# A change to a kernel

A Trainium2 kernel in raw Bass. Each change is traced through the code before it is run; then its result is given, and at the end why.

## The inputs

From the reference program:

~~~python
kernel_name = 'mk_decoder_postln_d1_seqx_r2_952c42'
~~~

The reference program's inputs, by name, type and shape:

~~~text
x: float32 [16, 512, 512]
ctx_1024: float32 [16, 512, 512]
L0_attn_Wqkv: float32 [1536, 512]
L0_attn_Wout: float32 [512, 512]
L0_attn_Wgate: float32 [512, 512]
L0_attn_bgate: float32 [512]
L0_attn_decay_param: float32 [16]
L0_ffn_w_gate: float32 [1536, 512]
L0_ffn_w_up: float32 [1536, 512]
L0_ffn_w_down: float32 [512, 1536]
~~~

## The kernel

This version passes the check below. Parts that the changes do not touch are left out, as marked.

~~~python
import math
import numpy as np
import concourse.bass as bass
from concourse import mybir
from contextlib import ExitStack
F32 = mybir.dt.float32
F32R = mybir.dt.float32r
I16 = mybir.dt.int16
U16 = mybir.dt.uint16
ALU = mybir.AluOpType
ACT = mybir.ActivationFunctionType
AX = mybir.AxisListType
P = 128
NB, T, HID = 16, 512, 512
NH = 16
INNER = 1536
KC = HID // P
TT = T // P
MT = INNER // P
# ... lines 20 to 25 left out
QMAX16 = 32767.0
# ... lines 27 to 35 left out
def wait(eng, sem, value):
    if isinstance(value, int) and value <= 0:
        return
    eng.wait_ge(sem, value)
# ... lines 40 to 51 left out
def prepare_weights(nc, w_attn, w_ffn, w_ffn_t, wah, wal):
    NA = 5
    AR = 3
    with ExitStack() as ctx:
        used = []
        ctx.callback(lambda: (nc.clear_and_free_semaphores(used), nc.all_engine_barrier()))
        def sb(name, shape, dt=F32):
            return ctx.enter_context(nc.sbuf_tensor(name, shape, dt))
        def sem(name):
            return phase_semaphore(nc, used, name)
# ... lines 62 to 70 left out
        turned = [ctx.enter_context(nc.psum_tensor(f"w_turned{i}", [P, WG, T], F32)) for i in range(2)]
        wa_in = [sem(f"wa_in{i}") for i in range(AR)]
        raw_in = [sem(f"w_raw_in{i}") for i in range(2)]
        stored = [sem(f"w_stored{i}") for i in range(2)]
# ... lines 75 to 143 left out
                def quantize(g, u):
                    dve.wait_ge(ratio_ready, g + 1)
                    dve.tensor_scalar(w_int[:, u], w_int[:, u], MAGIC, -MAGIC, ALU.add, ALU.add).then_inc(int_ready, 1)
                    dve.wait_ge(int_ready, g + 1)
                    wait(dve, turned_ready, g - 1)
                    dve.tensor_tensor(blocks(w_deq[:, u]), blocks(w_int[:, u]), per_block(blk_scale[:, u]),
                                      ALU.mult).then_inc(deq_ready, 1)
# ... lines 151 to 169 left out
                def turn(g, u):
                    pe.wait_ge(deq_ready, g + 1)
                    wait(pe, copied, g - 1)
                    for m in range(WG):
                        for k in range(KC):
                            mm = pe.transpose(turned[u][:, m, k * P:(k + 1) * P], w_deq[:, u, m, k * P:(k + 1) * P], ident[:])
                    mm.then_inc(turned_ready, 1)
# ... lines 177 to 207 left out
        def sb(name, shape, dt=F32):
            return ctx.enter_context(nc.sbuf_tensor(name, shape, dt))
        def sem(name):
            return phase_semaphore(nc, used, name)
# ... lines 212 to 269 left out
        oh_ready, ol_ready, diff_ready = sem("oh_ready"), sem("ol_ready"), sem("diff_ready")
        gate_ready, tanh_ready, gated, mixed = sem("gate_ready"), sem("tanh_ready"), sem("gated"), sem("mixed")
# ... lines 272 to 612 left out
                def product(out, stat, mov, between=None):
                    n = len(stat)
                    for k in range(n):
                        (sh, sl_), (mh, ml) = stat[k], mov[k]
                        pe.matmul(out, sh, mh, start=(k == 0), stop=False)
                        pe.matmul(out, sh, ml, start=False, stop=False)
                        if between:
                            between(k)
                        mm = pe.matmul(out, sl_, mh, start=False, stop=(k == n - 1))
                    return mm
# ... lines 623 to 717 left out
NCH = NB * 3
CH = 4 * T
QUICK = 2
GM = 4
NG = MT // GM
NS = 2 * NB
# ... lines 724 to 729 left out
def ffn_phase(nc, x2_dram, w_ffn_t, q_dram, up_dram, gate_dram, gs_dram, amax_x2, out):
    SILU_SURE = 0.28
    with ExitStack() as ctx:
        used = []
        ctx.callback(lambda: (nc.clear_and_free_semaphores(used), nc.all_engine_barrier()))
        def sb(name, shape, dt=F32):
            return ctx.enter_context(nc.sbuf_tensor(name, shape, dt))
        def sem(name):
            return phase_semaphore(nc, used, name)
# ... lines 739 to 741 left out
        raw = sb("ff_raw", [P, 3, CH])
        group = sb("ff_group", [P, 3, CH])
        q16 = sb("ff_q16", [P, 2, KC, T], I16)
        hi = sb("ff_hi", [P, 2, KC, T], F32R)
        lo = sb("ff_lo", [P, 2, KC, T], F32R)
# ... lines 747 to 759 stand in the diff
        packed_all = sb("ff_packed_all", [P, 1 + NCH * GM])
        scales = sb("ff_scales", [P, 12])
        gmag = sb("ff_gmag", [P, 1])
        top16 = sb("ff_top16", [P, 2], I16)
# ... lines 764 to 766 left out
        amax_o = sb("ff_amax_o", [P, 1])
        part_max = sb("ff_part_max", [P, 1])
        tmp = sb("ff_tmp", [P, 8])
        best = sb("ff_best", [P, 8])
        best_at = sb("ff_best_at", [P, 8], mybir.dt.uint32)
        go_through = sb("ff_go_through", [P, 1], mybir.dt.int32)
# ... lines 773 to 776 left out
        var_eps = sb("ff_var_eps", [P, TT])
# ... lines 778 to 783 stand in the diff
        s_x, inv_x, s_u, inv_u, s_g, inv_g, s_gs, inv_gs, gs_factor, s_o, inv_o, o_factor = (
# ... lines 785 to 791 left out
        stored = [sem(f"ff_stored{i}") for i in range(3)]
        gs_stored = [sem(f"ff_gs_stored{i}") for i in range(3)]
        consts, amax_all, scale_ready, tick_done = sem("ff_consts"), sem("ff_amax_all"), sem("ff_scale_ready"), sem("ff_tick_done")
        turned, q_ready, hi_ready, lo_ready = sem("ff_turned"), sem("ff_q_ready"), sem("ff_hi_ready"), sem("ff_lo_ready")
        out_ready, evacuated = sem("ff_out_ready"), sem("ff_evacuated")
# ... lines 797 to 804 stand in the diff
            sem("ff_a_in"), sem("ff_a_g16"), sem("ff_a_sig"), sem("ff_a_sr"), sem("ff_a_gs"), sem("ff_a_max"),
            sem("ff_a_taken"), sem("ff_gs_max_part"), sem("ff_gs_reduced"), sem("ff_gs_again"))
        b_in, b_g16, b_u16, b_sig, b_sr, b_gs, b_prod, b_max, b_taken, b_stored = (
            sem("ff_b_in"), sem("ff_b_g16"), sem("ff_b_u16"), sem("ff_b_sig"), sem("ff_b_sr"), sem("ff_b_gs"),
            sem("ff_b_prod"), sem("ff_b_max"), sem("ff_b_taken"), sem("ff_b_stored"))
        d_up_in = [sem(f"ff_d_up_in{i}") for i in range(3)]
        d_gs_in = [sem(f"ff_d_gs_in{i}") for i in range(3)]
        d_x2_in = [sem(f"ff_d_x2_in{i}") for i in range(2)]
        d_stored = [sem(f"ff_d_stored{i}") for i in range(2)]
        up16_ready, o_known, o16_ready, oh_ready, ol_ready = (
            sem("ff_up16_ready"), sem("ff_o_known"), sem("ff_o16_ready"), sem("ff_oh_ready"), sem("ff_ol_ready"))
# ... lines 816 to 825 left out
        with nc.Block() as block:
            @block.sync
            def _(sp):
# ... lines 829 to 831 left out
                def load_weights(i):
                    wait(sp, wl_ready, i - 1)
                    at = (NG + i, i - NG, i)[i // NG]
                    sp.dma_start(w_stage[:, i % 2], w_ffn_t[at]).then_inc(w_in[i % 2], 16)
                def store_q(b, par):
                    sp.wait_ge(q_ready, KC * (b + 1))
                    sp.dma_start(q_dram[:, b], q16[:, par]).then_inc(q_stored[par], 16)
# ... lines 839 to 842 left out
                def gate_step(b, par, ahead, loads=True):
                    for g in range(NG):
                        sp.wait_ge(evacuated, GM * (NG * b + g + 1))
                        sp.dma_start(gate_dram[NG * b + g], group[:, g]).then_inc(stored[g], 16)
                        if g == 1 and ahead:
                            store_q(b + 1, 1 - par)
                            if loads:
                                load_x2(b + 2, par)
                def load_gate(b, g):
                    sp.dma_start(raw[:, g], gate_dram[NG * b + g]).then_inc(raw_in[g], 16)
                def up_step(b, par, ahead):
                    if ahead:
                        load_q(b + 1, 1 - par, 16 * (NB // 2))
                    for g in range(NG):
                        t = NG * b + g
                        if ahead:
                            sp.wait_ge(sr_ready, t + 1)
                            load_gate(b + 1, g)
                        sp.wait_ge(gs_ready, t + 1)
# ... lines 862 to 874 stand in the diff
                    for u in range(2):
                        gate_step(2 * i + 1 + u, (1 + u) % 2, True)
                gate_step(NB - 3, 1, True)
                gate_step(NB - 2, 0, True, False)
# ... lines 879 to 888 left out
                load_weights(7)
# ... lines 890 to 892 left out
                up_step(NB - 1, 1, False)
# ... lines 894 to 906 stand in the diff
                    with sp.Fori(0, NCH - 1) as t:
                        sp.wait_ge(a_gs, t + 1)
                        sp.dma_start(group[:, 0], gate_dram[t + 1]).then_inc(a_in, 16)
                    sp.wait_ge(gs_again, 1)
                    sp.dma_start(group[:, 0], gate_dram[0]).then_inc(b_in, 16)
                    sp.dma_start(group[:, 1], up_dram[0]).then_inc(b_in, 16)
                    with sp.Fori(0, NCH - 1) as t:
                        sp.wait_ge(b_gs, t + 1)
                        sp.dma_start(gs_chunks[t], gs16[:, 0]).then_inc(b_stored, 16)
                        sp.wait_ge(b_taken, t + 2)
                        sp.dma_start(group[:, 0], gate_dram[t + 1]).then_inc(b_in, 16)
                        sp.dma_start(group[:, 1], up_dram[t + 1]).then_inc(b_in, 16)
                    sp.wait_ge(b_gs, NCH)
# ... lines 920 to 935 stand in the diff
                sp.wait_ge(o_reduced, 1)
                def down_loads(b, par, k, ahead):
                    if k is not None:
                        sp.wait_ge(d_stored[par], 16 * k)
                    sp.dma_start(x2_res[:, par], x2_dram[b]).then_inc(d_x2_in[par], 16)
                    if ahead:
                        for g in range(NG):
# ... lines 943 to 949 stand in the diff
                with sp.Fori(1, NB // 2 - 1) as i:
# ... lines 951 to 957 left out
            def _(pool):
# ... lines 959 to 982 left out
                with pool.Fori(0, (NB - 2) // 2) as i:
                    for u in range(2):
                        up_step(2 * i + 1 + u, (1 + u) % 2, True)
                up_step(NB - 1, 1, False)
                pool.wait_ge(packed_ready, 2)
                pool.partition_all_reduce(packed_all[:], packed[:], P, bass.bass_isa.ReduceOp.max).then_inc(all_ready, 1)
                every = all_needed(pool)
                with pool.If(every > 0):
                    pool.wait_ge(gs_max_part, 1)
# ... lines 992 to 1003 stand in the diff
                    pool.wait_ge(ve_ready, b + 1)
# ... lines 1005 to 1013 stand in the diff
                    for u in range(2):
                        for g in range(NG):
                            round_up(2 * i + u, u, g)
# ... lines 1017 to 1021 left out
            def _(act):
                def weights_high(i):
                    act.wait_ge(w_in[i % 2], 16 * (i // 2 + 1))
# ... lines 1025 to 1036 stand in the diff
                    act.wait_ge(q_in[par], 16 * (b // 2 + 1) if isinstance(b, int) else 16 * ((b - par) >> 1) + 16)
                    for c in range(KC):
                        act.activation(hi[:, par, c], q16[:, par, c], ACT.Copy).then_inc(hi_ready, 1)
                def evacuate(s, par, g, tiles):
                    for m in tiles:
                        n = MT * s + GM * g + m
                        act.wait_ge(out_ready, n + 1)
                        act.activation(group[:, g, m * T:(m + 1) * T], out_ps[(GM * g + m) % 6][:], ACT.Copy,
                                       scale=s_x).then_inc(evacuated, 1)
                def gate_step(b, par, ahead, first=False):
                    for g in range(NG):
# ... lines 1048 to 1058 stand in the diff
                    if not (first and g < 2):
                        act.wait_ge(gs_ready, t - 1)
                    act.activation(g16[:, (NG * par + g) % 2], raw[:, g], ACT.Copy, scale=inv_g).then_inc(g16_ready, 1)
                def gate_chunk_sigmoid(b, par, g):
# ... lines 1063 to 1111 stand in the diff
                gate_chunk_sigmoid(0, 0, 0)
# ... lines 1113 to 1118 left out
                with act.If(every > 0):
# ... lines 1120 to 1127 left out
                    with act.Fori(0, NCH) as t:
                        act.wait_ge(b_in, 32 * t + 32)
                        act.activation(g16[:, 1], group[:, 1], ACT.Copy, scale=inv_u).then_inc(b_u16, 1)
# ... lines 1131 to 1137 stand in the diff
                    for j in range(TT):
                        cols = slice(j * HID, (j + 1) * HID)
                        act.activation(x2_res[:, par, cols], x2_res[:, par, cols], ACT.Identity, scale=rstd[:, j:j + 1],
# ... lines 1141 to 1149 stand in the diff
                    act.activation(flat(hi[:, sl]), o16[:, sl].bitcast(I16), ACT.Copy).then_inc(oh_ready, 1)
# ... lines 1151 to 1164 left out
            def _(dve):
                def weights_low(i):
                    dve.wait_ge(wh_ready, i + 1)
                    dve.tensor_tensor(group_of(wl, i), w_stage[:, i % 2], group_of(wh, i).bitcast(F32),
                                      ALU.subtract).then_inc(wl_ready, 1)
                def low(s, par):
                    for c in range(KC):
                        dve.wait_ge(hi_ready, KC * s + c + 1)
                        dve.tensor_tensor(lo[:, par, c], q16[:, par, c], hi[:, par, c].bitcast(F32),
                                          ALU.subtract).then_inc(lo_ready, 1)
# ... lines 1175 to 1220 stand in the diff
                    for u in range(2):
                        gate_step(2 * i + 1 + u, (1 + u) % 2, True)
                gate_step(NB - 1, 1, False)
# ... lines 1224 to 1230 stand in the diff
                dve.wait_ge(sc, 1)
                n = quantizer(dve, s_g, inv_g, gmag[:], sc, 1)
                dve.tensor_scalar(top16[:, 0:1], gate_top_all[:, 0:1], inv_g, 0.0, ALU.mult, ALU.add).then_inc(top_ready, 1)
                dve.tensor_scalar(tmp[:, 3:4], s_g, SIG_STEP, None, ALU.mult).then_inc(sc, 1)
# ... lines 1235 to 1239 left out
                dve.wait_ge(sc, 4)
                dve.tensor_tensor(tmp[:, 4:5], amax_gs[:], tmp[:, 3:4], ALU.mult).then_inc(sc, 1)
                dve.wait_ge(sc, 5)
# ... lines 1243 to 1271 stand in the diff
                    with dve.Fori(0, NCH) as t:
# ... lines 1273 to 1282 stand in the diff
                    dve.tensor_copy(part_max[:], amax_gs[:]).then_inc(gs_max_part, 1)
                    dve.wait_ge(gs_reduced, 1)
                    dve.tensor_tensor(tmp[:, 4:5], tmp[:, 3:4], amax_gs[:], ALU.mult).then_inc(sc, 1)
                    dve.wait_ge(sc, 16)
# ... lines 1287 to 1291 left out
                    def product_again(t):
                        dve.wait_ge(b_sig, t + 1)
                        dve.tensor_scalar(sr16[:, 0], group[:, 0], 65536.0, 0.0, ALU.mult, ALU.add).then_inc(b_sr, 1)
                        dve.wait_ge(b_sr, t + 1)
                        wait(dve, b_stored, 16 * t)
# ... lines 1297 to 1305 stand in the diff
                    product_again(0)
# ... lines 1307 to 1319 stand in the diff
                dve.tensor_tensor(tmp[:, 1:2], tmp[:, 0:1], amax_o[:], ALU.mult).then_inc(o_known, 1)
                dve.wait_ge(o_known, 2)
                quantizer(dve, s_o, inv_o, tmp[:, 1:2], o_known, 2)
                dve.tensor_tensor(o_factor, tmp[:, 0:1], inv_o, ALU.mult).then_inc(o_known, 1)
                dve.wait_ge(o_known, 5)
                def product(b, par, g):
                    t = NG * b + g
# ... lines 1327 to 1338 stand in the diff
                    dve.wait_ge(d_x2_in[par], 16 * (k + 1))
                    for j in range(TT):
                        n = TT * b + j + 1
                        cols = slice(j * HID, (j + 1) * HID)
# ... lines 1343 to 1350 left out
                def norm_bias(b):
                    dve.wait_ge(rstd_ready, b + 1)
# ... lines 1353 to 1359 stand in the diff
                    ol_chunk(b, par, 1)
                    if k is not None:
                        sums(b - 1, 1 - par, k)
# ... lines 1363 to 1369 stand in the diff
                down_step(3, 1, 1)
# ... lines 1371 to 1374 left out
                down_step(NB - 1, 1, NB // 2 - 1, ahead=False)
                norm_bias(NB - 2)
                sums(NB - 1, 1, NB // 2 - 1)
                norm_bias(NB - 1)
# ... lines 1379 to 1390 stand in the diff
                    if not (first and m < 6):
                        pe.wait_ge(evacuated, MT * s + m - 5)
                    for k in range(KC):
# ... lines 1394 to 1396 left out
                        mm = pe.matmul(o, wl[:, m, k], hi[:, par, k], start=False, stop=(k == KC - 1))
                    mm.then_inc(out_ready, 1)
                def step(s, par, turn_next=False, weights=None, first=False):
                    pe.wait_ge(lo_ready, KC * (s + 1))
                    for m in range(MT):
# ... lines 1402 to 1412 stand in the diff
                    for u in range(2):
# ... lines 1414 to 1420 left out
                        step(2 * i + u, u)
# ... lines 1422 to 1431 stand in the diff
                                mh, ml = (w[:, g * KC:(g + 1) * KC, k] for w in (wh, wl))
                                pe.matmul(o, hi[:, sl, k, rows], mh, start=(g == 0 and k == 0), stop=False)
                                pe.matmul(o, hi[:, sl, k, rows], ml, start=False, stop=False)
                                mm = pe.matmul(o, lo[:, sl, k, rows], mh, start=False, stop=(g == NG - 1 and k == KC - 1))
# ... lines 1436 to 1449 left out
    up_dram = scratch("up_products", (NCH, P, CH))
# ... lines 1451 to 1483 left out
    rows = r.results[0]["out_rows"]
    return np.ascontiguousarray(rows.transpose(0, 2, 1, 3)).reshape(NB, T, HID)
~~~

## The check

Each version is built for the chip and then run in the instruction-level simulator with its race detector on. The run must end, and the outputs must be finite and agree with the reference within bounds. A version can fail by a data race, a semaphore race, a deadlock, NaN or inf, wrong values, a read of memory that it has not written, or a refusal by the build. The simulator fills memory that was never written with NaN and refuses most reads of bytes that still belong to an earlier tile. The race detector takes semaphore waits and drains, with what follows from them, as order. Queue order serves between TensorE's matmuls and transposes, except in the row-tile case below; on another engine it does not order a compute instruction's write after an earlier compute instruction's read, whatever the distance. It also counts as data races, when nothing orders them, two engines on one PSUM bank and 32-partition quadrant, reads included; two matmuls from different row tiles of one tiling mode into one bank and quadrant; and two Pool instructions in which different Q7 cores both read or both write the same 16 partitions, the cores being counted from each operand's start partition. A wait on an engine's compute instruction covers its earlier compute instructions. Most reads of SBUF or PSUM bytes last written under another tensor's name are refused, padding included.

## Change 1, to the kernel above

~~~diff
--- before.py
+++ after.py
@@ -747,13 +747,14 @@
         g16 = sb("ff_g16", [P, 2, CH], I16)
         sr16 = sb("ff_sr16", [P, 2, CH], U16)
         gs16 = sb("ff_gs16", [P, 3, CH], I16)
-        prod = sb("ff_prod", [P, 2, CH])
+        up_abs = sb("ff_up_abs", [P, 2, CH])
         cand_g = sb("ff_cand_g", [P, QUICK, T], I16)
         cand_u = sb("ff_cand_u", [P, QUICK, T], I16)
+        cand_up = sb("ff_cand_up", [P, QUICK, T])
+        cells = sb("ff_cells", [P, 2, GM])
         ident = sb("ff_ident", [P, P])
         gate_max = sb("ff_gate_max", [P, 2, NCH])
-        up_max = sb("ff_up_max", [P, NCH])
-        cell_max = sb("ff_cell_max", [P, NCH * GM])
+        up_max = sb("ff_up_max", [P, NCH + GM - 1])
         gate_top = sb("ff_gate_top", [P, 2])
         gate_top_all = sb("ff_gate_top_all", [P, 2])
         packed = sb("ff_packed", [P, 1 + NCH * GM])
@@ -778,6 +779,7 @@
         rstd = sb("ff_rstd", [P, TT])
         nmr = sb("ff_nmr", [P, TT])
         x2 = raw
+        cell_max = packed[:, 1:]
         up16, o16, x2_res = g16, sr16, group
         banks = [ctx.enter_context(nc.psum_tensor(f"ff_ps{i}", [P, T], F32)) for i in range(8)]
         turn_ps, out_ps = banks[0:2], banks[2:8]
@@ -797,8 +799,10 @@
         gate_max_ready, gate_top_ready, gate_top_known = sem("ff_gate_max_ready"), sem("ff_gate_top_ready"), sem("ff_gate_top_known")
         top_ready, top_sig_ready, gs_known = sem("ff_top_ready"), sem("ff_top_sig_ready"), sem("ff_gs_known")
         g16_ready, sig_ready, sr_ready, gs_ready = sem("ff_g16_ready"), sem("ff_sig_ready"), sem("ff_sr_ready"), sem("ff_gs_ready")
-        up_max_ready, prod_ready, cell_ready = sem("ff_up_max_ready"), sem("ff_prod_ready"), sem("ff_cell_ready")
+        up_max_ready, abs_ready, search_ready, cell_ready = (
+            sem("ff_up_max_ready"), sem("ff_abs_ready"), sem("ff_search_ready"), sem("ff_cell_ready"))
         sc, packed_ready, all_ready, decided = sem("ff_sc"), sem("ff_packed_ready"), sem("ff_all_ready"), sem("ff_decided")
+        cells_known, amax_o_clear = sem("ff_cells_known"), sem("ff_amax_o_clear")
         cand_in, cand_ready, cand_prod, o_max_part, o_reduced = (
             sem("ff_cand_in"), sem("ff_cand_ready"), sem("ff_cand_prod"), sem("ff_o_max_part"), sem("ff_o_reduced"))
         a_in, a_g16, a_sig, a_sr, a_gs, a_max, a_taken, gs_max_part, gs_reduced, gs_again = (
@@ -862,13 +866,15 @@
                         sp.dma_start(gs_dram[b, g], gs16[:, g]).then_inc(gs_stored[g], 16)
                         sp.wait_ge(evacuated, GM * (NG * (NB + b) + g + 1))
                         sp.dma_start(up_dram[t], group[:, g]).then_inc(stored[g], 16)
+                        if not ahead and g == 1:
+                            load_weights(2 * NG + 2)
                 load_x2(0, 0)
                 load_weights(0)
                 load_weights(1)
                 load_x2(1, 1)
-                store_q(0, 0)
                 load_weights(2)
                 load_weights(3)
+                store_q(0, 0)
                 load_weights(4)
                 gate_step(0, 0, True)
                 with sp.Fori(0, (NB - 2) // 2 - 1) as i:
@@ -894,13 +900,20 @@
                 for g in range(NG):
                     sp.wait_ge(sr_ready, NCH - NG + g + 1)
                     sp.dma_start(raw[:, g], up_dram[g]).then_inc(d_up_in[g], 16)
-                load_weights(8)
                 for g in range(NG):
                     sp.wait_ge(gs_stored[g], 16 * NB)
                     sp.wait_ge(stored[g], 16 * NS)
                 gs_chunks = gs_dram.rearrange("b g p c -> (b g) p c")
                 def load_gs(b, g):
                     sp.dma_start(gs16[:, g], gs_dram[b, g]).then_inc(d_gs_in[g], 16)
+                sp.wait_ge(cells_known, 1)
+                places = [sp.value_load(best_at[0:1, n:n + 1], min_val=0, max_val=NCH * GM - 1) for n in range(QUICK)]
+                for n in range(QUICK):
+                    chunk = nc.s_assert_within(places[n] >> 2, 0, NCH - 1, skip_runtime_bounds_check_because=(
+                        "a cell below NCH * GM shifted by two is below NCH"))
+                    cols = bass.ds((places[n] & 3) * T, T)
+                    sp.dma_start(cand_up[:, n], up_dram[chunk, :, cols]).then_inc(cand_in, 16)
+                    sp.dma_start(cand_g[:, n], gs_chunks[chunk, :, cols]).then_inc(cand_in, 16)
                 every = all_needed(sp)
                 with sp.If(every > 0):
                     sp.dma_start(group[:, 0], gate_dram[0]).then_inc(a_in, 16)
@@ -920,16 +933,10 @@
                     sp.dma_start(gs_chunks[NCH - 1], gs16[:, 0]).then_inc(b_stored, 16)
                     sp.wait_ge(b_stored, 16 * NCH)
                     sp.wait_ge(b_taken, NCH + 1)
+                    sp.wait_ge(cand_in, 32 * QUICK)
                     for g in range(NG):
                         load_gs(0, g)
                 with sp.Else():
-                    cells = [sp.value_load(best_at[0:1, n:n + 1], min_val=0, max_val=NCH * GM - 1) for n in range(QUICK)]
-                    for n in range(QUICK):
-                        chunk = nc.s_assert_within(cells[n] >> 2, 0, NCH - 1, skip_runtime_bounds_check_because=(
-                            "a cell below NCH * GM shifted by two is below NCH"))
-                        cols = bass.ds((cells[n] & 3) * T, T)
-                        sp.dma_start(cand_g[:, n], gs_chunks[chunk, :, cols]).then_inc(cand_in, 16)
-                        sp.dma_start(prod[:, 0, n * T:(n + 1) * T], up_dram[chunk, :, cols]).then_inc(cand_in, 16)
                     sp.wait_ge(cell_ready, NCH)
                     for g in range(NG):
                         load_gs(0, g)
@@ -943,7 +950,7 @@
                             t = NG * b + g
                             sp.wait_ge(up16_ready, t + 1)
                             sp.dma_start(raw[:, g], up_dram[t + NG]).then_inc(d_up_in[g], 16)
-                            sp.wait_ge(o16_ready, t + 1)
+                            sp.wait_ge(o16_ready, t + TT)
                             load_gs(b + 1, g)
                 down_loads(0, 0, None, True)
                 down_loads(1, 1, None, True)
@@ -992,12 +999,11 @@
                     pool.partition_all_reduce(amax_gs[:], amax_gs[:], P, bass.bass_isa.ReduceOp.max).then_inc(gs_reduced, 1)
                 with pool.Else():
                     pool.memset(part_max[:], 0.0).then_inc(gs_reduced, 1)
-                def round_up(b, par, g, first=False):
+                def round_up(b, par, g):
                     t = NG * b + g
                     pool.wait_ge(d_up_in[g], 16 * (b + 1))
-                    if not (first and g < 2):
-                        pool.wait_ge(o16_ready, t - 1)
-                    pool.wait_ge(tick_done, NCH + t)
+                    pool.wait_ge(o16_ready, t + TT - 2)
+                    pool.wait_ge(tick_done, NCH + t - 2)
                     pool.tensor_tensor(tick[:], mhalf[:, 0:1], mhalf[:, 0:1], ALU.mult).then_inc(tick_done, 1)
                     pool.tensor_scalar(up16[:, (NG * par + g) % 2], raw[:, g], inv_u, 0.0, ALU.mult, ALU.add).then_inc(up16_ready, 1)
                 def root(b):
@@ -1005,9 +1011,8 @@
                     pool.tensor_tensor(rstd[:], var_eps[:], mhalf[:], ALU.pow).then_inc(rstd_ready, 1)
                 pool.wait_ge(o_max_part, 1)
                 pool.partition_all_reduce(amax_o[:], amax_o[:], P, bass.bass_isa.ReduceOp.max).then_inc(o_reduced, 1)
-                round_up(0, 0, 0, True)
-                round_up(0, 0, 1, True)
-                round_up(0, 0, 2, True)
+                pool.wait_ge(up16_ready, 2)
+                round_up(0, 0, 2)
                 for g in range(NG):
                     round_up(1, 1, g)
                 with pool.Fori(1, NB // 2) as i:
@@ -1025,12 +1030,12 @@
                     if i >= NG:
                         act.wait_ge(out_ready, MT * (NB * (i // NG) - 1) + GM * (i % NG + 1))
                     act.activation(group_of(wh, i), w_stage[:, i % 2], ACT.Copy).then_inc(wh_ready, 1)
-                def quantize(b, par):
-                    for c in range(KC):
+                def quantize(b, par, tiles, turn_to=turn_ps):
+                    for c in tiles:
                         act.wait_ge(turned, KC * b + c + 1)
                         if c == 0 and not (isinstance(b, int) and b < 2):
                             act.wait_ge(q_stored[par], 16 * (b // 2) if isinstance(b, int) else 16 * ((b - par) >> 1))
-                        act.activation(q16[:, par, c], turn_ps[c % 2][:], ACT.Copy, scale=inv_x).then_inc(q_ready, 1)
+                        act.activation(q16[:, par, c], turn_to[c % len(turn_to)][:], ACT.Copy, scale=inv_x).then_inc(q_ready, 1)
                         act.wait_ge(q_ready, KC * b + c + 1)
                         act.activation(hi[:, par, c], q16[:, par, c], ACT.Copy).then_inc(hi_ready, 1)
                 def high(b, par):
@@ -1048,11 +1053,14 @@
                         if not first:
                             act.wait_ge(stored[g], 16 * b)
                             act.wait_ge(gate_max_ready, 2 * (NG * (b - 1) + g) + 2)
-                        evacuate(b, par, g, range(GM))
-                        if first and g < NG - 1:
-                            weights_high(g + 1)
+                        evacuate(b, par, g, (0, 1))
                         if g == 1 and ahead:
-                            quantize(b + 1, 1 - par)
+                            quantize(b + 1, 1 - par, (2, 3))
+                        evacuate(b, par, g, (2, 3))
+                        if g == 0 and ahead:
+                            quantize(b + 1, 1 - par, (0, 1))
+                        if not ahead:
+                            weights_high(NG + g)
                 def gate_chunk_16(b, par, g, first=False):
                     t = NG * b + g
                     act.wait_ge(raw_in[g], 16 * (b + 1))
@@ -1063,49 +1071,49 @@
                     t = NG * b + g
                     act.wait_ge(g16_ready, t + 1)
                     act.activation(raw[:, g], g16[:, (NG * par + g) % 2], ACT.Sigmoid, scale=s_g).then_inc(sig_ready, 1)
+                def magnitude(t, par, g, cols=slice(0, CH)):
+                    act.activation(up_abs[:, (NG * par + g) % 2, cols], group[:, g, cols], ACT.Abs).then_inc(abs_ready, 1)
                 def up_step(b, par, ahead, first=False):
                     for g in range(NG):
+                        t = NG * b + g
                         nb, npar, ng = (b, par, g + 1) if g < NG - 1 else (b + 1, 1 - par, 0)
-                        more = g < NG - 1 or ahead
                         act.wait_ge(stored[g], 16 * (NB + b))
                         if first:
                             act.wait_ge(gate_max_ready, 2 * (NG * (NB - 1) + g) + 2)
                         else:
-                            act.wait_ge(up_max_ready, NG * (b - 1) + g + 1)
-                            act.wait_ge(prod_ready, NG * (b - 1) + g + 1)
-                        evacuate(NB + b, par, g, (0, 1))
-                        if more:
+                            act.wait_ge(up_max_ready, t - 2)
+                        if g == NG - 1 and not ahead:
+                            act.wait_ge(search_ready, GM * (t - 1))
+                            for m in range(GM):
+                                evacuate(NB + b, par, g, (m,))
+                                act.wait_ge(evacuated, GM * (NG * (NB + b) + g) + m + 1)
+                                magnitude(t, par, g, slice(m * T, (m + 1) * T))
+                        else:
+                            evacuate(NB + b, par, g, (0, 1))
                             gate_chunk_16(nb, npar, ng, first and ng > 0)
-                        evacuate(NB + b, par, g, (2,))
-                        if more:
+                            evacuate(NB + b, par, g, (2,))
                             gate_chunk_sigmoid(nb, npar, ng)
-                        evacuate(NB + b, par, g, (3,))
-                        if first and g < NG - 1:
-                            weights_high(NG + g + 1)
+                            evacuate(NB + b, par, g, (3,))
+                            act.wait_ge(evacuated, GM * (NG * (NB + b) + g + 1))
+                            wait(act, search_ready, GM * (t - 1))
+                            magnitude(t, par, g)
+                        if g == 0 and ahead:
+                            high(b + 1, 1 - par)
                         if not ahead:
                             weights_high(2 * NG + g)
-                        if g == 1 and ahead:
-                            high(b + 1, 1 - par)
                 weights_high(0)
+                weights_high(1)
                 act.wait_ge(scale_ready, 2)
-                quantize(0, 0)
+                quantize(0, 0, range(KC), banks[0:KC])
+                weights_high(2)
                 gate_step(0, 0, True, True)
                 gate_step(1, 1, True)
                 with act.Fori(1, (NB - 2) // 2) as i:
                     for u in range(2):
                         gate_step(2 * i + u, u, True)
                 gate_step(NB - 2, 0, True)
-                act.wait_ge(stored[0], 16 * (NB - 1))
-                act.wait_ge(gate_max_ready, 2 * (NG * (NB - 2)) + 2)
-                evacuate(NB - 1, 1, 0, range(GM))
-                weights_high(NG)
-                act.wait_ge(stored[1], 16 * (NB - 1))
-                act.wait_ge(gate_max_ready, 2 * (NG * (NB - 2) + 1) + 2)
-                evacuate(NB - 1, 1, 1, range(GM))
+                gate_step(NB - 1, 1, False)
                 high(0, 0)
-                act.wait_ge(stored[2], 16 * (NB - 1))
-                act.wait_ge(gate_max_ready, 2 * (NG * (NB - 2) + 2) + 2)
-                evacuate(NB - 1, 1, 2, range(GM))
                 act.wait_ge(top_ready, 1)
                 act.activation(top_sig[:], top16[:, 0:1], ACT.Sigmoid, scale=s_g).then_inc(top_sig_ready, 1)
                 gate_chunk_16(0, 0, 0, True)
@@ -1131,7 +1139,7 @@
                         gate_again(b_g16, b_sig, b_g16, t + 1, group[:, 0])
                 with act.Else():
                     act.wait_ge(cand_in, 32 * QUICK)
-                    act.activation(cand_u[:].rearrange("p n t -> p (n t)"), prod[:, 0, 0:QUICK * T], ACT.Copy,
+                    act.activation(cand_u[:].rearrange("p n t -> p (n t)"), cand_up[:].rearrange("p n t -> p (n t)"), ACT.Copy,
                                    scale=inv_u).then_inc(cand_ready, 1)
                 def normalise(b, par):
                     act.wait_ge(nmr_ready, b + 1)
@@ -1141,9 +1149,18 @@
                                        bias=nmr[:, j:j + 1]).then_inc(norm_ready, 1)
                     act.wait_ge(norm_ready, TT * (b + 1))
                     act.dma_start(out[b], x2_res[:, par]).then_inc(d_stored[par], 16)
+                def oh_first():
+                    for j in range(TT):
+                        rows = slice(j * P, (j + 1) * P)
+                        act.wait_ge(o16_ready, j + 1)
+                        act.activation(hi[:, 0, :, rows], o16[:, 0].bitcast(I16).rearrange("p (k t) -> p k t", t=T)[:, :, rows],
+                                       ACT.Copy).then_inc(oh_ready, 1)
                 def oh_chunk(b, par, g):
                     t = NG * b + g
-                    act.wait_ge(o16_ready, t + 1)
+                    if isinstance(b, int) and t == 0:
+                        oh_first()
+                        return
+                    act.wait_ge(o16_ready, t + TT)
                     if not (isinstance(b, int) and b == 0 and g < 2):
                         act.wait_ge(part_used, TT * (t - 1))
                     sl = (NG * par + g) % 2
@@ -1175,46 +1192,59 @@
                 def gate_step(b, par, ahead, first=False):
                     for g in range(NG):
                         t = NG * b + g
-                        if g == 2 and ahead:
+                        if g == 1 and ahead:
                             low(b + 1, 1 - par)
-                        if first and g > 0:
-                            weights_low(g)
+                        if first and g == 0:
+                            weights_low(2)
                         dve.wait_ge(evacuated, GM * (t + 1))
                         dve.tensor_reduce(gate_max[:, 0, bass.ds(t, 1)], group[:, g], AX.X, ALU.max).then_inc(gate_max_ready, 1)
                         dve.tensor_reduce(gate_max[:, 1, bass.ds(t, 1)], group[:, g], AX.X, ALU.min, negate=True).then_inc(gate_max_ready, 1)
-                def gated(b, par, g):
+                        if not ahead:
+                            weights_low(NG + g)
+                def gated(b, par, g, after=None):
                     t = NG * b + g
                     sl = (NG * par + g) % 2
                     dve.wait_ge(sr_ready, t + 1)
                     if not (isinstance(b, int) and b == 0):
                         dve.wait_ge(gs_stored[g], 16 * b)
+                    if after is not None:
+                        dve.wait_ge(abs_ready, after + 1)
+                        dve.wait_ge(gs_ready, after + 1)
+                        wait(dve, cell_ready, after - 1)
                     dve.scalar_tensor_tensor(gs16[:, g], sr16[:, sl], gs_factor, g16[:, sl], ALU.mult, ALU.mult).then_inc(gs_ready, 1)
+                def search(par, g, m):
+                    sl = (NG * par + g) % 2
+                    cols = slice(m * T, (m + 1) * T)
+                    dve.tensor_tensor_reduce(up_abs[:, sl, cols], gs16[:, g, cols], up_abs[:, sl, cols], 1.0, -3e38, ALU.mult, ALU.max,
+                                             cells[:, sl, m:m + 1]).then_inc(search_ready, 1)
+                def keep_cells(t, par, g):
+                    dve.wait_ge(search_ready, GM * (t + 1))
+                    dve.tensor_copy(cell_max[:, bass.ds(GM * t, GM)], cells[:, (NG * par + g) % 2]).then_inc(cell_ready, 1)
                 def up_step(b, par, ahead, first=False):
                     for g in range(NG):
                         t = NG * b + g
-                        nb, npar, ng = (b, par, g + 1) if g < NG - 1 else (b + 1, 1 - par, 0)
-                        if g == 2 and ahead:
+                        if g == 1 and ahead:
                             low(NB + b + 1, 1 - par)
-                        if first and g > 0:
-                            weights_low(NG + g)
-                        dve.wait_ge(evacuated, GM * (NG * (NB + b) + g + 1))
-                        dve.tensor_reduce(up_max[:, bass.ds(t, 1)], group[:, g], AX.X, ALU.max,
+                        pb, ppar, pg = (b, par, g - 1) if g > 0 else (b - 1, 1 - par, NG - 1)
+                        if first and g == 0:
+                            gated(b, par, g)
+                            continue
+                        dve.wait_ge(evacuated, GM * (NG * (NB + pb) + pg + 1))
+                        dve.tensor_reduce(up_max[:, bass.ds(t - 1, 1)], group[:, pg], AX.X, ALU.max,
                                           apply_absolute_value=True).then_inc(up_max_ready, 1)
-                        dve.wait_ge(gs_ready, t + 1)
-                        dve.tensor_tensor(prod[:, 0], gs16[:, g], group[:, g], ALU.mult).then_inc(prod_ready, 1)
-                        dve.wait_ge(prod_ready, t + 1)
-                        dve.tensor_reduce(cell_max[:, bass.ds(GM * t, GM)], prod[:, 0].rearrange("p (m t) -> p m t", t=T), AX.X,
-                                          ALU.max, apply_absolute_value=True).then_inc(cell_ready, 1)
-                        if g < NG - 1 or ahead:
-                            gated(nb, npar, ng)
-                        if not ahead and g < NG - 1:
-                            weights_low(2 * NG + g)
+                        gated(b, par, g, t - 1)
+                        for m in range(GM):
+                            search(ppar, pg, m)
+                        keep_cells(t - 1, ppar, pg)
+                        if not ahead and g > 0:
+                            weights_low(2 * NG + g - 1)
+                weights_low(0)
+                weights_low(1)
                 dve.wait_ge(amax_all, 1)
                 dve.tensor_scalar(s_x, amax_x2[:], 1.0 / QMAX16, TINY, ALU.mult, ALU.max).then_inc(scale_ready, 1)
                 dve.wait_ge(scale_ready, 1)
                 dve.reciprocal(inv_x, s_x).then_inc(scale_ready, 1)
                 dve.wait_ge(scale_ready, 2)
-                weights_low(0)
                 low(0, 0)
                 gate_step(0, 0, True, True)
                 with dve.Fori(0, (NB - 2) // 2) as i:
@@ -1224,7 +1254,6 @@
                 dve.wait_ge(gate_max_ready, 2 * NCH)
                 for n in range(2):
                     dve.tensor_reduce(gate_top[:, n:n + 1], gate_max[:, n], AX.X, ALU.max).then_inc(gate_top_ready, 1)
-                weights_low(NG)
                 low(NB, 0)
                 dve.wait_ge(gate_top_known, 1)
                 dve.tensor_tensor(gmag[:], gate_top_all[:, 0:1], gate_top_all[:, 1:2], ALU.max).then_inc(sc, 1)
@@ -1243,29 +1272,45 @@
                 n = quantizer(dve, s_gs, inv_gs, tmp[:, 4:5], sc, 5)
                 dve.tensor_tensor(gs_factor, tmp[:, 3:4], inv_gs, ALU.mult).then_inc(gs_known, 1)
                 dve.wait_ge(gs_known, 1)
-                gated(0, 0, 0)
+                dve.tensor_scalar(tmp[:, 5:6], inv_gs, SILU_SURE, 1.0, ALU.mult, ALU.add).then_inc(sc, 1)
+                dve.memset(amax_o[:], 0.0).then_inc(amax_o_clear, 1)
                 up_step(0, 0, True, True)
                 with dve.Fori(0, (NB - 2) // 2) as i:
                     for u in range(2):
                         up_step(2 * i + 1 + u, (1 + u) % 2, True)
                 up_step(NB - 1, 1, False)
-                dve.wait_ge(up_max_ready, NCH)
+                dve.wait_ge(cell_ready, NCH - 2)
+                dve.wait_ge(gs_ready, NCH)
+                for m in range(GM):
+                    cols = slice(m * T, (m + 1) * T)
+                    dve.wait_ge(evacuated, MT * NS - GM + m + 1)
+                    dve.tensor_reduce(up_max[:, NCH - 1 + m:NCH + m], group[:, NG - 1, cols], AX.X, ALU.max,
+                                      apply_absolute_value=True).then_inc(up_max_ready, 1)
+                    dve.wait_ge(abs_ready, NCH + m)
+                    search(1, NG - 1, m)
+                dve.wait_ge(up_max_ready, NCH + GM - 1)
                 dve.tensor_reduce(packed[:, 0:1], up_max[:], AX.X, ALU.max).then_inc(packed_ready, 1)
-                dve.wait_ge(cell_ready, NCH)
-                dve.tensor_copy(packed[:, 1:], cell_max[:]).then_inc(packed_ready, 1)
-                dve.memset(amax_o[:], 0.0).then_inc(sc, 1)
+                dve.wait_ge(search_ready, GM * NCH)
+                dve.tensor_copy(cell_max[:, GM * (NCH - 1):], cells[:, (NG + NG - 1) % 2]).then_inc(cell_ready, 1)
                 dve.wait_ge(all_ready, 1)
                 dve.max(best[:], packed_all[:, 1:]).then_inc(sc, 1)
                 dve.wait_ge(sc, 9)
+                dve.max_index(best_at[:], best[:], packed_all[:, 1:]).then_inc(cells_known, 1)
                 n = quantizer(dve, s_u, inv_u, packed_all[:, 0:1], sc, 9)
-                dve.max_index(best_at[:], best[:], packed_all[:, 1:]).then_inc(sc, 1)
-                dve.scalar_tensor_tensor(tmp[:, 1:2], s_u, 2.0 * QMAX16, best[:, QUICK:QUICK + 1], ALU.mult, ALU.add).then_inc(sc, 1)
+                dve.scalar_tensor_tensor(tmp[:, 6:7], tmp[:, 5:6], packed_all[:, 0:1], best[:, QUICK:QUICK + 1],
+                                         ALU.mult, ALU.max).then_inc(sc, 1)
+                dve.wait_ge(sc, 12)
+                dve.scalar_tensor_tensor(tmp[:, 1:2], s_u, 2.0 * QMAX16, tmp[:, 6:7], ALU.mult, ALU.add).then_inc(sc, 1)
                 dve.wait_ge(sc, 13)
                 dve.tensor_tensor(tmp[:, 2:3], tmp[:, 1:2], best[:, 0:1], ALU.is_ge).then_inc(sc, 1)
                 dve.wait_ge(sc, 14)
-                dve.scalar_tensor_tensor(tmp[:, 5:6], tmp[:, 4:5], SILU_SURE, tmp[:, 2:3], ALU.is_lt, ALU.max).then_inc(sc, 1)
+                dve.scalar_tensor_tensor(tmp[:, 7:8], tmp[:, 4:5], SILU_SURE, tmp[:, 2:3], ALU.is_lt, ALU.max).then_inc(sc, 1)
                 dve.wait_ge(sc, 15)
-                dve.tensor_copy(go_through[:], tmp[:, 5:6]).then_inc(decided, 1)
+                dve.tensor_copy(go_through[:], tmp[:, 7:8]).then_inc(decided, 1)
+                weights_low(2 * NG + NG - 1)
+                def round_up(g):
+                    dve.wait_ge(d_up_in[g], 16)
+                    dve.tensor_scalar(up16[:, g], raw[:, g], inv_u, 0.0, ALU.mult, ALU.add).then_inc(up16_ready, 1)
                 every = all_needed(dve)
                 with dve.If(every > 0):
                     dve.memset(amax_gs[:], 0.0).then_inc(a_taken, 1)
@@ -1273,10 +1318,10 @@
                         dve.wait_ge(a_sig, t + 1)
                         dve.tensor_scalar(sr16[:, 0], group[:, 0], 65536.0, 0.0, ALU.mult, ALU.add).then_inc(a_sr, 1)
                         dve.wait_ge(a_sr, t + 1)
-                        dve.tensor_tensor(prod[:, 0], g16[:, 0], sr16[:, 0], ALU.mult).then_inc(a_gs, 1)
+                        dve.tensor_tensor(up_abs[:, 0], g16[:, 0], sr16[:, 0], ALU.mult).then_inc(a_gs, 1)
                         dve.wait_ge(a_gs, t + 1)
                         dve.wait_ge(a_taken, t + 1)
-                        dve.tensor_reduce(part_max[:], prod[:, 0], AX.X, ALU.max, apply_absolute_value=True).then_inc(a_max, 1)
+                        dve.tensor_reduce(part_max[:], up_abs[:, 0], AX.X, ALU.max, apply_absolute_value=True).then_inc(a_max, 1)
                         dve.wait_ge(a_max, t + 1)
                         dve.tensor_tensor(amax_gs[:], amax_gs[:], part_max[:], ALU.max).then_inc(a_taken, 1)
                     dve.wait_ge(a_taken, NCH + 1)
@@ -1297,9 +1342,9 @@
                         dve.scalar_tensor_tensor(gs16[:, 0], sr16[:, 0], gs_factor, g16[:, 0], ALU.mult, ALU.mult).then_inc(b_gs, 1)
                         dve.wait_ge(b_gs, t + 1)
                         dve.wait_ge(b_u16, t + 1)
-                        dve.tensor_tensor(prod[:, 0], gs16[:, 0], g16[:, 1], ALU.mult).then_inc(b_prod, 1)
+                        dve.tensor_tensor(up_abs[:, 0], gs16[:, 0], g16[:, 1], ALU.mult).then_inc(b_prod, 1)
                         dve.wait_ge(b_prod, t + 1)
-                        dve.tensor_reduce(part_max[:], prod[:, 0], AX.X, ALU.max, apply_absolute_value=True).then_inc(b_max, 1)
+                        dve.tensor_reduce(part_max[:], up_abs[:, 0], AX.X, ALU.max, apply_absolute_value=True).then_inc(b_max, 1)
                         dve.wait_ge(b_max, t + 1)
                         dve.tensor_tensor(amax_o[:], amax_o[:], part_max[:], ALU.max).then_inc(b_taken, 1)
                         dve.wait_ge(b_taken, t + 2)
@@ -1307,13 +1352,16 @@
                     with dve.Fori(1, NCH) as t:
                         product_again(t)
                     dve.memset(part_max[:], 0.0).then_inc(o_max_part, 1)
+                    round_up(0)
+                    round_up(1)
                 with dve.Else():
+                    round_up(0)
                     dve.wait_ge(cand_ready, 1)
-                    dve.tensor_tensor(prod[:, 1, 0:QUICK * T], cand_g[:].rearrange("p n t -> p (n t)"),
+                    dve.tensor_tensor(up_abs[:, 1, 0:QUICK * T], cand_g[:].rearrange("p n t -> p (n t)"),
                                       cand_u[:].rearrange("p n t -> p (n t)"), ALU.mult).then_inc(cand_prod, 1)
                     dve.wait_ge(cand_prod, 1)
-                    dve.tensor_reduce(amax_o[:], prod[:, 1, 0:QUICK * T], AX.X, ALU.max, apply_absolute_value=True).then_inc(o_max_part, 1)
-                weights_low(2 * NG + NG - 1)
+                    dve.tensor_reduce(amax_o[:], up_abs[:, 1, 0:QUICK * T], AX.X, ALU.max, apply_absolute_value=True).then_inc(o_max_part, 1)
+                    round_up(1)
                 dve.wait_ge(o_reduced, 1)
                 dve.tensor_tensor(tmp[:, 0:1], s_gs, s_u, ALU.mult).then_inc(o_known, 1)
                 dve.wait_ge(o_known, 1)
@@ -1327,12 +1375,27 @@
                     sl = (NG * par + g) % 2
                     dve.wait_ge(d_gs_in[g], 16 * (b + 1))
                     dve.wait_ge(up16_ready, t + 1)
-                    wait(dve, ol_ready, t - 1)
+                    if not (isinstance(b, int) and t < 2):
+                        dve.wait_ge(ol_ready, t + TT - 2)
                     dve.scalar_tensor_tensor(o16[:, sl].bitcast(I16), gs16[:, g], o_factor, up16[:, sl],
                                              ALU.mult, ALU.mult).then_inc(o16_ready, 1)
+                def first_chunk():
+                    gs0, o0, up0 = (a.rearrange("p (k t) -> p k t", t=T) for a in (gs16[:, 0], o16[:, 0].bitcast(I16), up16[:, 0]))
+                    dve.wait_ge(d_gs_in[0], 16)
+                    dve.wait_ge(up16_ready, 1)
+                    for j in range(TT + 1):
+                        if j < TT:
+                            rows = slice(j * P, (j + 1) * P)
+                            dve.scalar_tensor_tensor(o0[:, :, rows], gs0[:, :, rows], o_factor, up0[:, :, rows],
+                                                     ALU.mult, ALU.mult).then_inc(o16_ready, 1)
+                        if j > 0:
+                            rows = slice((j - 1) * P, j * P)
+                            dve.wait_ge(oh_ready, j)
+                            dve.tensor_tensor(lo[:, 0, :, rows], o0[:, :, rows], hi[:, 0, :, rows].bitcast(F32),
+                                              ALU.subtract).then_inc(ol_ready, 1)
                 def ol_chunk(b, par, g):
                     sl = (NG * par + g) % 2
-                    dve.wait_ge(oh_ready, NG * b + g + 1)
+                    dve.wait_ge(oh_ready, NG * b + g + TT)
                     dve.tensor_tensor(flat(lo[:, sl]), o16[:, sl].bitcast(I16), flat(hi[:, sl]).bitcast(F32),
                                       ALU.subtract).then_inc(ol_ready, 1)
                 def sums(b, par, k):
@@ -1353,7 +1416,8 @@
                     dve.scalar_tensor_tensor(nmr[:], msum[:], -0.5, rstd[:], ALU.mult, ALU.mult).then_inc(nmr_ready, 1)
                 def down_step(b, par, k=None, bias=True, ahead=True):
                     product(b, par, 1)
-                    ol_chunk(b, par, 0)
+                    if not isinstance(b, int) or b > 0:
+                        ol_chunk(b, par, 0)
                     if k is not None and bias:
                         norm_bias(b - 2)
                     product(b, par, 2)
@@ -1363,7 +1427,7 @@
                     if ahead:
                         product(b + 1, 1 - par, 0)
                     ol_chunk(b, par, 2)
-                product(0, 0, 0)
+                first_chunk()
                 down_step(0, 0)
                 down_step(1, 1, 0, False)
                 down_step(2, 0, 0)
@@ -1379,12 +1443,12 @@
             @block.tensor
             def _(pe):
                 pe.wait_ge(consts, 3)
-                def turn(b, par, tiles):
+                def turn(b, par, tiles, turn_to=turn_ps):
                     pe.wait_ge(x2_in[par], 16 * (b // 2 + 1) if isinstance(b, int) else 16 * ((b - par) >> 1) + 16)
                     for c in tiles:
-                        wait(pe, q_ready, KC * b + c - 1)
+                        wait(pe, q_ready, KC * b + c - 1 if turn_to is turn_ps else 0)
                         for j in range(TT):
-                            mm = pe.transpose(turn_ps[c % 2][:, j * P:(j + 1) * P],
+                            mm = pe.transpose(turn_to[c % len(turn_to)][:, j * P:(j + 1) * P],
                                               x2[:, par, j * HID + c * P:j * HID + (c + 1) * P], ident[:])
                         mm.then_inc(turned, 1)
                 def tile(s, par, m, first):
@@ -1402,11 +1466,11 @@
                         if weights is not None and m % GM == 0:
                             pe.wait_ge(wl_ready, weights + m // GM + 1)
                         tile(s, par, m, first)
+                        if m == 3 and turn_next:
+                            turn(s + 1, 1 - par, (0, 1))
                         if m == 5 and turn_next:
-                            turn(s + 1, 1 - par, (0, 1))
-                        if m == 7 and turn_next:
                             turn(s + 1, 1 - par, (2, 3))
-                turn(0, 0, range(KC))
+                turn(0, 0, range(KC), banks[0:KC])
                 step(0, 0, True, 0, True)
                 step(1, 1, True)
                 with pe.Fori(1, (NB - 2) // 2) as i:
@@ -1422,10 +1486,14 @@
                 def down_step(b, par):
                     for g in range(NG):
                         sl = (NG * par + g) % 2
-                        pe.wait_ge(ol_ready, NG * b + g + 1)
+                        t = NG * b + g
+                        if not isinstance(b, int) or t > 0:
+                            pe.wait_ge(ol_ready, t + TT)
                         if g == 0 and (not isinstance(b, int) or b > 1):
                             pe.wait_ge(sum_ready, TT * (b - 1))
                         for j in range(TT):
+                            if isinstance(b, int) and t == 0:
+                                pe.wait_ge(ol_ready, j + 1)
                             rows = slice(j * P, (j + 1) * P)
                             o = banks[TT * par + j][:].rearrange("p (m n) -> p m n", n=P)
                             for k in range(KC):
~~~

### Trace

1. Hunks in order.
- Buffers: `prod` becomes `up_abs`. `cand_up` and `cells` are new. `up_max` widens to `NCH + GM - 1` = 51 columns. `cell_max` stops being a tensor and becomes the view `packed[:, 1:]`.
- Semaphores: `prod_ready` goes. `abs_ready`, `search_ready`, `cells_known` and `amax_o_clear` arrive.
- SP: `load_weights(8)` moves into the last up step, `store_q(0, 0)` moves later, the candidate DMAs leave the Else branch, and the wait before `load_gs` becomes `t + TT`.
- Pool: `round_up` thresholds shift, and chunks 0 and 1 go to the Vector engine.
- ACT: quantize is split, weights move, `magnitude` and `oh_first` are added.
- DVE: `search` and `keep_cells` replace product and reduce, the packing of cells changes, scalars move, `first_chunk` is added.
- PE: the first turn uses banks 0 to 3, turns move to m == 3 and 5, and `ol_ready` waits shift.

2. Space. `up_abs` equals `prod` in size. `cand_up` adds 2 * 512 * 4 = 4096 bytes per partition, `cells` 32 and `up_max` 12; the old `cell_max` gave back 48 * 4 * 4 = 768. The total cannot be formed, since other allocations are left out. Growth is about 3.3 KiB.

3. Start-up weights. SP's `load_weights(2)` waits for `wl_ready` 1 and `load_weights(3)` for 2. DVE now runs `weights_low(0)` and `weights_low(1)` first, and ACT runs `weights_high(0)` and `(1)` first. Those inputs are loads 0 and 1, which SP issues without a wait on DVE. `store_q(0, 0)` then needs `q_ready` 4 from ACT's first quantize, which needs the turn; PE waits only for x2 and the constants. `load_weights(4)` needs `wl_ready` 3, from `weights_low(2)` in `if first and g == 0`, fed by ACT's `weights_high(2)`. This progresses.

4. First turn into banks 0 to 3. Could the first output tiles, `out_ps` = banks 2 to 7, overwrite turned data still being read? `tile` with `first and m < 6` skips the evacuated wait. However, `step` begins with `pe.wait_ge(lo_ready, KC * (s + 1))` = 4. Each low waits for `hi_ready` c + 1, and ACT's hi for c follows its wait for `q_ready` c + 1. Four lows therefore mean all four banks have been read.

5. Up-phase slots. ACT at t writes `up_abs` slot t % 2 after `wait(act, search_ready, GM * (t - 1))`. The search of chunk t - 2 is the one that brings the count to 4 * (t - 1). At t = 2 that is 4, the searches of chunk 0. Group g is refilled after `up_max_ready` t - 2, which is the reduce of chunk t - 3; for t = 3 the count is 1, chunk 0. The search reads `up_abs`, not `group`.

6. DVE at t = 0 does `gated` and `continue`. At t = 1 it waits for `evacuated` of chunk 0, reduces `up_max` column 0, and `gated(..., 0)` waits for `abs_ready` 1 and `gs_ready` 1; both were produced earlier. Four searches raise `search_ready` to 4, and `keep_cells(0)` waits for 4 and writes packed columns 1 to 4. ACT at step t asks for `gs_ready` t at most, before chunk t + 1's conversion, and DVE reaches that from `abs_ready` t - 1. No cycle shows here.

7. Last up step. At t = 47 DVE has kept cells up to chunk 46, so `cell_ready` is 47. The tail reduces chunk 47 in four pieces into columns 47 to 50, each behind `evacuated` MT * NS - GM + m + 1 = 381 to 384. ACT's four partial magnitudes raise `abs_ready` from 47 to 51, and the waits are 48 to 51. ACT's wait there is `search_ready` 4 * 46 = 184, met when chunk 45's searches end. `load_weights(8)` needs `wl_ready` 7, from `weights_low(6)` at g = 1, with ACT's `weights_high(6)` at g = 0. This progresses.

8. Packing. DVE then runs `dve.tensor_reduce(packed[:, 0:1], ...).then_inc(packed_ready, 1)`. The removed pair was the same reduce plus `dve.tensor_copy(packed[:, 1:], cell_max[:]).then_inc(packed_ready, 1)`. Its replacement is `dve.tensor_copy(cell_max[:, GM * (NCH - 1):], ...).then_inc(cell_ready, 1)`, which raises `cell_ready` to 48 and leaves `packed_ready` alone. Who waits for `packed_ready`?

9. Pool's printed line, outside every hunk, is `pool.wait_ge(packed_ready, 2)`, directly before `pool.partition_all_reduce(packed_all[:], packed[:], ...).then_inc(all_ready, 1)`. The hunks in Pool's block begin at old line 992, after it, so the wait for 2 stands. In the old code the two removed-or-kept increments gave exactly 2. In the new code the only printed increment gives 1, and no added line increments `packed_ready`. An extra increment in an unseen line would have made the old wait passable before the copy, which would race on `packed`; nothing printed suggests one.

10. Consequence by queue. Pool stops at `packed_ready` 1 < 2. DVE reaches `dve.wait_ge(all_ready, 1)`, which only that Pool reduce increments, and stops. `cells_known`, incremented by `max_index` after it, stays 0, so SP stops at `sp.wait_ge(cells_known, 1)`. `decided` never rises either, so ACT has nothing further to complete on. No branch avoids this, because every path passes the reduce.

11. Other places. The `sc` counts: the `tmp[:, 5:6]` operation replaces the old memset as the eighth, `max` is ninth, the quantizer takes two, `tmp[:, 6:7]` is twelfth, then 13, 14 and 15; the waits 12 to 15 agree. The candidate DMAs' offsets and bounds are as before. `round_up` for t = 2 waits for `tick_done` NCH and `o16_ready` 4, which `first_chunk` supplies. For t = 3 it needs NCH + 1, met by its own earlier tick. `product` at t = 2 waits for `ol_ready` 4, raised by `first_chunk`. `load_gs` behind `t + TT` also agrees with four increments for chunk 0.

12. Weighing. Steps 3 to 7 and 11 turned up no race in the printed lines. The lost `packed_ready` increment is certain on every schedule and sits before the candidate and down parts. The forecast is a hang: Pool waits for a count of 2 that DVE never supplies, while DVE waits for Pool's `all_ready`.

Verdict before the run: it deadlocks (chance of passing: 3 in 100).

### Result

The version deadlocked.

~~~text
DeadlockException: Deadlock detected!
simulate(): machine quiescent with 16 timeline(s) still parked — deadlock:
  The program has branches, so an instruction said to be still to come may never run.
  Core 0: PL is stuck at I-4521 (PartitionAllRedu
~~~

## Trying a fix

Steps 8 to 10 found this fault: PL stuck at I-4521, the all-reduce behind the `packed_ready` wait for 2 with only 1 supplied. The repair waits for that 1 and for `cell_ready` NCH = 48, the last cells; SP's Else branch needs that same 48, so the increment stays.

~~~diff
--- before.py
+++ after.py
@@ -992,5 +992,6 @@
                         up_step(2 * i + 1 + u, (1 + u) % 2, True)
                 up_step(NB - 1, 1, False)
-                pool.wait_ge(packed_ready, 2)
+                pool.wait_ge(packed_ready, 1)
+                pool.wait_ge(cell_ready, NCH)
                 pool.partition_all_reduce(packed_all[:], packed[:], P, bass.bass_isa.ReduceOp.max).then_inc(all_ready, 1)
                 every = all_needed(pool)
~~~

The 47 calls of `keep_cells` and the tail copy give `cell_ready` 48, and `packed_ready` reaches 1 earlier on the same queue. Pool therefore reads a complete `packed`, and `all_ready` releases DVE. No space or increment is added. The remaining risk is a second fault in the candidate, `round_up` or `first_chunk` code, which the hang kept from running; the recounted thresholds there agree. A pass is likely. Chance of passing: 87 in 100.

The patched version passed the check.

The pass confirms that the 2 count was the whole hang and that, on the path the inputs took, nothing behind it fails; the patched version was not run on a chip. It cures the fault and gives up nothing. If `every` > 0, SP rewrites `gs_chunks` before its `cand_in` wait.

## Why change 1 failed

A wait for a count that no instruction supplies cannot pass; the rule comes from the code. A chip would hang as well: the debugging page of the Trainium skill lists unsatisfiable semaphore waits among the causes of hangs. Before the change the full copy into `packed[:, 1:]` carried the second increment, so the wait for 2 was met and also ordered the cells before Pool's read.

The trace in hindsight. The forecast was right, for the right cause; steps 8 to 10 decided it, by asking who else raises `packed_ready`. Step 8 is false in "The removed pair was the same reduce plus": the reduce line is unchanged context, and of the two increments only the copy's was removed. The counts in steps 7 and 11 recount correctly: 184, 381 to 384, 48 to 51, and `sc` 12 to 15. Step 9 rested on no unseen line incrementing `packed_ready`, and the hang bears that out. The pass of the patched version agrees, in the simulator, with steps 3 to 7 and 11, which found no race in the lines they read. The trace named no second fault, and did not ask what the moved candidate reads meet when `every` > 0.

To carry over. When an instruction is removed, as here a copy whose source became a view of its destination, list every semaphore increment it carried and recount each unchanged wait on that semaphore, on the other engines too. A wait that also ordered the bytes it wrote must then cover the instructions that now write them.
